# A change to a kernel

A Trainium2 kernel in raw Bass. Each change is traced through the code before it is run; then its result is given, and at the end why.

## The inputs

The reference program's inputs, by name, type and shape:

~~~text
dense_ctx: float32 [1024, 16]
ids: int32 [1024, 32]
tbl_0: float32 [1250, 64]
tbl_1: float32 [12500, 64]
tbl_2: float32 [12500, 64]
tbl_3: float32 [125000, 64]
tbl_4: float32 [125000, 64]
tbl_5: float32 [12500, 64]
tbl_6: float32 [125000, 64]
tbl_7: float32 [1250, 64]
tbl_8: float32 [1000, 64]
tbl_9: float32 [12500, 64]
tbl_10: float32 [1000, 64]
tbl_11: float32 [12500, 64]
tbl_12: float32 [1250, 64]
tbl_13: float32 [1000, 64]
tbl_14: float32 [12500, 64]
tbl_15: float32 [1250, 64]
tbl_16: float32 [1000, 64]
tbl_17: float32 [12500, 64]
tbl_18: float32 [1000, 64]
tbl_19: float32 [1250, 64]
tbl_20: float32 [1250, 64]
tbl_21: float32 [1000, 64]
tbl_22: float32 [1000, 64]
tbl_23: float32 [12500, 64]
tbl_24: float32 [1000, 64]
tbl_25: float32 [1250, 64]
tbl_26: float32 [1250, 64]
tbl_27: float32 [1250, 64]
tbl_28: float32 [1000, 64]
tbl_29: float32 [1000, 64]
tbl_30: float32 [1000, 64]
tbl_31: float32 [1000, 64]
W_top1: float32 [208, 512]
b_top1: float32 [512]
W_top2: float32 [512, 256]
b_top2: float32 [256]
W_top3: float32 [256, 1]
L0_rec_W1: float32 [128, 1024]
L0_rec_b1: float32 [128]
L0_rec_W2: float32 [128, 2048]
L0_rec_b2: float32 [128]
~~~

## The kernel

This version passes the check below.

~~~python
import concourse.bass as bass
from concourse import mybir
from contextlib import ExitStack
B = 1024
F = 32
D = 64
O = 128
H = 64
DENSE = 16
HID1, HID2 = 512, 256
M1, M2 = HID1 // 128, HID2 // 128
P = 128
CB = 8
N = CB * D
CHUNKS = B // CB
PAIRS = CHUNKS // 2
BT = B // P
GS = P // F
PAIR_GATHERS = 2 * CB // GS
ROW = B * D + 1024
SH = P // F
HALF = F // 2
REM = 2 * HALF
K1 = HALF // SH
K2 = F // SH - K1
A2 = H // F
T_NEAR = A2 * K1
T_SPLIT = T_NEAR + K2
U = 6
def build_dlrm(nc, a):
    fp32 = mybir.dt.float32
    fp32r = mybir.dt.float32r
    i32 = mybir.dt.int32
    ALU = mybir.AluOpType
    ACT = mybir.ActivationFunctionType
    ctx = ExitStack()
    with ctx:
        def sb(name, shape, dt=fp32):
            return ctx.enter_context(nc.sbuf_tensor(name, shape, dt))
        def ps(name, shape):
            return ctx.enter_context(nc.psum_tensor(name, shape, fp32))
        def sem(name):
            return ctx.enter_context(nc.semaphore(name))
        emb = nc.dram_tensor("emb_rows", [2 * F, ROW], fp32, kind="Internal")
        ids_n = sb("ids_n", [PAIRS, GS, PAIR_GATHERS, F], i32)
        ids_f = sb("ids_f", [PAIRS, PAIR_GATHERS, F * GS])
        table_row = sb("table_row", [P, 1])
        idx_all = sb("idx_all", [P, PAIR_GATHERS, PAIRS], i32)
        idx = [sb(f"idx_{s}", [P, PAIR_GATHERS], i32) for s in range(3)]
        gathered = [sb(f"gathered_{s}", [P, PAIR_GATHERS, D]) for s in range(3)]
        ident = sb("ident", [P, P])
        bias1 = sb("bias1", [P, 1])
        bias2 = sb("bias2", [P, 1])
        w1T = sb("w1T", [P, K1, O])
        w1remT = sb("w1remT", [3 * REM, 2, O], fp32r)
        w2T = sb("w2T", [P, K2, O])
        w2hi = sb("w2hi", [P, T_SPLIT, O], fp32r)
        w2lo = sb("w2lo", [P, T_SPLIT, O], fp32r)
        w16hi = sb("w16hi", [P, HALF], fp32r)
        h0 = [sb(f"h0_{s}", [P, N]) for s in range(2)]
        near = [sb(f"near_{s}", [P, K1, N]) for s in range(3)]
        far = [sb(f"far_{s}", [P, K2, N]) for s in range(2)]
        rem_a = sb("rem_a", [REM, N])
        rem_b = sb("rem_b", [REM, N])
        rem_prod = sb("rem_prod", [REM, N])
        rem_parts = sb("rem_parts", [3 * REM, N], fp32r)
        prod1 = sb("prod1", [P, K1, N])
        x1 = sb("x1", [H, N])
        x1rep = sb("x1rep", [P, A2, N])
        pnear = sb("pnear", [P, A2, K1, N])
        pfar = sb("pfar", [P, A2, K2, N])
        phi = sb("phi", [P, T_SPLIT, N], fp32r)
        plo = sb("plo", [P, T_SPLIT, N], fp32r)
        z1 = sb("z1", [P, B])
        z2 = sb("z2", [P, B])
        dense_n = sb("dense_n", [P, BT, DENSE])
        wt1a = sb("wt1a", [P, HID1])
        wt1b = sb("wt1b", [P, HID1])
        wt2 = sb("wt2", [P, HID1 // P, HID2])
        wt3 = sb("wt3", [P, HID2 // P])
        bt1 = sb("bt1", [P, HID1 // P])
        bt2 = sb("bt2", [P, HID2 // P])
        y = sb("y", [1, B])
        acc1 = [ps(f"acc1_{s}", [P, N]) for s in range(2)]
        acc2 = [ps(f"acc2_{s}", [P, N]) for s in range(2)]
        x1p = [ps(f"x1p_{s}", [P, A2 * N]) for s in range(2)]
        tp = [x1p[1][:, h * N:(h + 1) * N] for h in range(2)]
        top_acc = [acc1[0], acc1[1], tp[0], tp[1]]
        w1n = near[2][:, 0:2, :].rearrange("o a n -> o (a n)")
        w1rem = [near[2][:, 2, 3 * REM * u:3 * REM * (u + 1)] for u in range(2)]
        w2n = far[1][:, :, :].rearrange("o a n -> o (a n)")
        w1wide = prod1[:, :, :].rearrange("o a n -> o (a n)")
        w2wide = pnear[:, :, :, :].rearrange("o a k n -> o (a k n)")
        w2staged = pfar[:, 0, :, :]
        w1staged = pfar[:, 1, 0, :]
        hid1 = [pnear[:, 0, :, :], pnear[:, 1, :, :]]
        hid2 = [prod1[:, 2 * h:2 * h + 2, :] for h in range(2)]
        w1_in = sem("w1_in")
        w2_in = sem("w2_in")
        small_in = sem("small_in")
        top_in = sem("top_in")
        ids_in = sem("ids_in")
        ids_float = sem("ids_float")
        ids_turned = sem("ids_turned")
        idx_all_ready = sem("idx_all_ready")
        idx_ready = sem("idx_ready")
        lookups_begun = sem("lookups_begun")
        rows_gathered = [sem(f"rows_gathered_{s}") for s in range(3)]
        emb_stored = sem("emb_stored")
        top_zero = sem("top_zero")
        ident_zero = sem("ident_zero")
        ident_ready = sem("ident_ready")
        w1_step = sem("w1_step")
        w1_staged = sem("w1_staged")
        w1_second = sem("w1_second")
        w2_wide = sem("w2_wide")
        w2_second = sem("w2_second")
        far_staged = sem("far_staged")
        near_staged = sem("near_staged")
        part_hi = sem("part_hi")
        tp_filled = sem("tp_filled")
        tp_copied = sem("tp_copied")
        near_in = [sem(f"near_in_{s}") for s in range(3)]
        far_in = [sem(f"far_in_{s}") for s in range(2)]
        x1rep_in = sem("x1rep_in")
        x1p_ready = sem("x1p_ready")
        rem_in = sem("rem_in")
        rem_prod_ready = sem("rem_prod_ready")
        rem_hi_ready = sem("rem_hi_ready")
        rem_lo_ready = sem("rem_lo_ready")
        stores_begun = sem("stores_begun")
        copies_begun = sem("copies_begun")
        p1_ready = sem("p1_ready")
        pnear_ready = sem("pnear_ready")
        pfar_ready = sem("pfar_ready")
        hi_near_ready = sem("hi_near_ready")
        hi_far_ready = sem("hi_far_ready")
        lo_near_ready = sem("lo_near_ready")
        lo_far_ready = sem("lo_far_ready")
        hi_near_used = sem("hi_near_used")
        far_used = sem("far_used")
        lo_used = sem("lo_used")
        acc1_ready = sem("acc1_ready")
        acc2_ready = sem("acc2_ready")
        x1_ready = sem("x1_ready")
        z1_ready = sem("z1_ready")
        z2_ready = sem("z2_ready")
        dense_placed = sem("dense_placed")
        top_mm = sem("top_mm")
        top_ready = sem("top_ready")
        y_mm = sem("y_mm")
        y_ready = sem("y_ready")
        y_stored = sem("y_stored")
        GATHERS = 16 * PAIR_GATHERS
        STORES = 16 * 2
        LOADS = 16 * (1 + K1)
        SMALL_DMAS = 3
        TOP_DMAS = 7
        def diagonals(wide, shift, row0=0):
            base = wide[:, 64 * row0 + shift:64 * row0 + shift + 1]
            return bass.AP(base.tensor, base.offset, [list(base.ap[0]), [SH, K1], [65, F], [1, SH]])
        def in_tiles(staged):
            return staged.rearrange("o (k i q) -> o k i q", k=K1, i=F)
        def columns(staged):
            return [staged[:, k * P:(k + 1) * P] for k in range(K1)]
        def flat(t):
            return t.rearrange("p k o -> p (k o)")
        W1_TURN = (columns(w1staged), P)
        REM_TURN = (w1rem, 3 * REM)
        FAR_TURNS = [(columns(w2staged[:, h, :]), P) for h in range(A2)]
        NEAR_TURNS = [(columns(w2staged[:, A2 + h, :]), P) for h in range(A2)]
        DENSE_TURNS = [([dense_n[:, 4 * h + t, :] for t in range(4)], DENSE) for h in range(2)]
        N_TURNS = 2 + len(FAR_TURNS) + len(NEAR_TURNS) + len(DENSE_TURNS)
        def software_pipeline(eng, step):
            for c in range(U):
                step(c, 0, c, c)
            turns = CHUNKS // U - 1
            with eng.Fori(1, turns) as turn:
                for u in range(U):
                    step(turn * U + u, turn, u, None)
            for c in range(turns * U, CHUNKS):
                step(c, c // U, c % U, c)
        def within(at, ahead):
            return at is None or at + ahead < CHUNKS
        def begun(at):
            return at is None or at > 0
        block = ctx.enter_context(nc.Block())
        @block.gpsimd
        def _(pool):
            nc.gpsimd.memset(ident[:, :], 0.0).then_inc(ident_zero, 1)
            pool.wait_ge(ident_zero, 1)
            nc.gpsimd.affine_select(out=ident[:, :], in_=ident[:, :], compare_op=ALU.not_equal, fill=1.0,
                                    base=0, pattern=[[-1, P]], channel_multiplier=1).then_inc(ident_ready, 1)
            nc.gpsimd.memset(wt1a[0:H, :], 0.0)
            nc.gpsimd.memset(z1[0:H, :], 0.0).then_inc(top_zero, 1)
            pool.wait_ge(idx_all_ready, 1)
            def place_idx(pair, s):
                nc.gpsimd.tensor_copy(idx[s][:, :].unsqueeze(2), idx_all[:, :, bass.ds(pair, 1)]).then_inc(idx_ready, 1)
                pool.wait_ge(idx_ready, pair + 1)
                pool.sem_inc(lookups_begun, 1)
            def gather(g, s):
                nc.gpsimd.indirect_dma_start(
                    out=gathered[s][:, g, :], out_offset=None, in_=a["tables"],
                    in_offset=bass.IndirectOffsetOnAxis(ap=idx[s][:, g:g + 1], axis=0)).then_inc(rows_gathered[s], 16)
            def remainder_products(pair):
                pool.wait_ge(rem_in, 32 * pair + 32)
                pool.wait_ge(rem_lo_ready, pair)
                nc.gpsimd.tensor_tensor(rem_prod[:, :], rem_a[:, :], rem_b[:, :], ALU.mult).then_inc(rem_prod_ready, 1)
            for pair in range(3):
                place_idx(pair, pair)
                for g in range(PAIR_GATHERS):
                    gather(g, pair)
            def step(c, turn, u, at):
                pair, odd = turn * (U // 2) + u // 2, u % 2
                if within(at, 2):
                    pool.wait_ge(acc1_ready, c + 2)
                    pool.wait_ge(near_in[(u + 2) % 3], LOADS * (turn * (U // 3)) + LOADS * ((u + 2) // 3 + 1))
                    nc.gpsimd.tensor_tensor(prod1[:, :, :], near[(u + 2) % 3][:, :, :],
                                            h0[odd][:, :].unsqueeze(1).to_broadcast([P, K1, N]), ALU.mult
                                            ).then_inc(p1_ready, 1)
                if odd and within(at, 3):
                    remainder_products(pair + 2)
                if not odd and within(at, 2):
                    pool.wait_ge(rem_hi_ready, pair + 2)
                    pool.wait_ge(p1_ready, c + 3)
                    nc.gpsimd.tensor_tensor(rem_parts[2 * REM:3 * REM, :], rem_prod[:, :],
                                            rem_parts[0:REM, :].bitcast(fp32), ALU.subtract).then_inc(rem_lo_ready, 1)
                    pool.wait_ge(rem_lo_ready, pair + 2)
                if within(at, 7 - odd):
                    if not odd:
                        pool.wait_ge(emb_stored, STORES * pair + STORES)
                        place_idx(pair + 3, u // 2)
                    for g in range(2 * odd, 2 * odd + 2):
                        gather(g, u // 2)
            remainder_products(1)
            software_pipeline(pool, step)
        @block.sync
        def _(sp):
            sp.dma_start(ids_n[:, :, :, :], a["ids"].rearrange("(r q g) f -> r q g f", q=GS, g=PAIR_GATHERS)
                         ).then_inc(ids_in, 16)
            sp.dma_start(table_row[:, :], a["table_rows"]).then_inc(ids_in, 16)
            sp.dma_start(w1n, a["L0_rec_W1"]).then_inc(w1_in, 16)
            sp.dma_start(w2n, a["L0_rec_W2"]).then_inc(w2_in, 16)
            sp.dma_start(bias1[:, :], a["L0_rec_b1"].rearrange("(p one) -> p one", one=1)).then_inc(small_in, 16)
            sp.dma_start(bias2[:, :], a["L0_rec_b2"].rearrange("(p one) -> p one", one=1)).then_inc(small_in, 16)
            sp.dma_start(dense_n[:, :, :], a["dense_ctx"].rearrange("(t p) c -> p t c", p=P)).then_inc(small_in, 16)
            def load_near(col, s2, s3):
                sp.dma_start(h0[s2][:, :], bass.AP(emb, col, [[ROW, F], [0, SH], [1, N]])).then_inc(near_in[s3], 16)
                for k in range(K1):
                    src = bass.AP(emb, SH * k * ROW + col, [[ROW, F], [ROW, SH], [1, N]])
                    sp.dma_start(near[s3][:, k, :], src).then_inc(near_in[s3], 16)
            def load_far(col, s):
                for k in range(K2):
                    src = bass.AP(emb, SH * (K1 + k) * ROW + col, [[ROW, F], [ROW, SH], [1, N]])
                    sp.dma_start(far[s][:, k, :], src).then_inc(far_in[s], 16)
            def load_rem(col):
                for t, f0 in ((rem_a, 0), (rem_b, HALF)):
                    src = bass.AP(emb, f0 * ROW + col, [[ROW, HALF], [N, 2], [1, N]])
                    sp.dma_start(t[:, :], src).then_inc(rem_in, 16)
            def replicate_x1():
                for h in range(A2):
                    src = x1[F * h:F * (h + 1), :].unsqueeze(1).to_broadcast([F, SH, N])
                    sp.dma_start(x1rep[:, h, :], src).then_inc(x1rep_in, 16)
            def store_rows(pair, s, fills):
                sp.wait_ge(rows_gathered[s], GATHERS * fills)
                sp.sem_inc(stores_begun, 1)
                for f0 in (0, F):
                    dst = bass.AP(emb, f0 * ROW + pair * (2 * N), [[ROW, F], [PAIR_GATHERS * D, GS], [1, PAIR_GATHERS * D]])
                    sp.dma_start(dst, gathered[s][:, :, :]).then_inc(emb_stored, 16)
            store_rows(0, 0, 1)
            sp.wait_ge(emb_stored, STORES)
            load_rem(0)
            load_near(0, 0, 0)
            load_far(0, 0)
            load_near(N, 1, 1)
            store_rows(1, 1, 1)
            sp.wait_ge(x1_ready, 1)
            replicate_x1()
            sp.wait_ge(w2_wide, 1)
            sp.wait_ge(w2_second, 1)
            load_far(N, 1)
            sp.wait_ge(emb_stored, 2 * STORES)
            sp.wait_ge(rem_prod_ready, 1)
            load_rem(2 * N)
            sp.wait_ge(tp_copied, 2)
            sp.wait_ge(p1_ready, 1)
            load_near(2 * N, 0, 2)
            sp.wait_ge(top_zero, 1)
            sp.dma_start(wt1a[0:DENSE, :], a["W_top1"][2 * O - H:2 * O - H + DENSE, :]).then_inc(top_in, 16)
            sp.dma_start(wt1a[H:P, :], a["W_top1"][0:O - H, :]).then_inc(top_in, 16)
            sp.dma_start(wt1b[:, :], a["W_top1"][O - H:2 * O - H, :]).then_inc(top_in, 16)
            sp.dma_start(wt2[:, :, :], a["W_top2"].rearrange("(k p) n -> p k n", p=P)).then_inc(top_in, 16)
            with nc.allow_non_contiguous_dma(reason="short columns of biases"):
                sp.dma_start(wt3[:, :], a["W_top3"].rearrange("(k p) one -> p (k one)", p=P)).then_inc(top_in, 16)
                sp.dma_start(bt1[:, :], a["b_top1"].rearrange("(k p) -> p k", p=P)).then_inc(top_in, 16)
                sp.dma_start(bt2[:, :], a["b_top2"].rearrange("(k p) -> p k", p=P)).then_inc(top_in, 16)
            def step(c, turn, u, at):
                pair, odd = turn * (U // 2) + u // 2, u % 2
                if within(at, 1):
                    sp.wait_ge(x1_ready, c + 2)
                    sp.sem_inc(copies_begun, 1)
                    sp.wait_ge(x1p_ready, c + 1)
                    replicate_x1()
                if odd and within(at, 3):
                    sp.wait_ge(emb_stored, STORES * pair + 3 * STORES)
                    sp.wait_ge(rem_prod_ready, pair + 2)
                    load_rem((c + 3) * N)
                if within(at, 3):
                    sp.wait_ge(pnear_ready, c + 1)
                    sp.wait_ge(p1_ready, c + 2)
                    load_near((c + 3) * N, 1 - odd, u % 3)
                if within(at, 2):
                    sp.wait_ge(pfar_ready, c + 1)
                    load_far((c + 2) * N, odd)
                if not odd and within(at, 5):
                    store_rows(pair + 2, (u // 2 + 2) % 3, turn + (u // 2 + 2) // 3 + 1)
            software_pipeline(sp, step)
            sp.wait_ge(y_ready, 2)
            sp.dma_start(a["out"].rearrange("b one -> one b"), y[:, :]).then_inc(y_stored, 16)
            sp.wait_ge(y_stored, 16)
        @block.vector
        def _(dve):
            dve.wait_ge(ids_in, 32)
            nc.vector.tensor_copy(ids_f[:, :, :].rearrange("r g (f q) -> r g f q", q=GS),
                                  ids_n[:, :, :, :].rearrange("r q g f -> r g f q")).then_inc(ids_float, 1)
            dve.wait_ge(ids_turned, 1)
            nc.vector.tensor_scalar(idx_all[:, :, :], tp[0][:, 0:PAIR_GATHERS * PAIRS].rearrange(
                "p (g r) -> p g r", g=PAIR_GATHERS), table_row[:, :], None, ALU.add).then_inc(idx_all_ready, 1)
            dve.wait_ge(w1_in, 16)
            w1im = w1n.rearrange("o (i m) -> o i m", i=F)
            w1mi = w1n.rearrange("o (m i) -> o i m", i=F)
            wide1 = w1wide.rearrange("o (i m) -> o i m", m=2 * F)
            nc.vector.tensor_tensor(wide1[:, :, 0:F], w1im, w1mi, ALU.add)
            nc.vector.tensor_tensor(wide1[:, :, F:2 * F], w1im, w1mi, ALU.add)
            for u in range(2):
                last = nc.vector.memset(w1rem[u], 0.0)
            last.then_inc(w1_step, 1)
            dve.wait_ge(w1_step, 1)
            nc.vector.tensor_copy(w1wide[:, 0:65 * (F - 1) + 1:65], w1n[:, 0:(F + 1) * (F - 1) + 1:F + 1]).then_inc(w1_step, 1)
            w16 = w1wide[:, HALF:HALF + 65 * (HALF - 1) + 1:65]
            nc.vector.tensor_copy(w16hi[:, :], w16).then_inc(w1_step, 1)
            dve.wait_ge(w1_step, 3)
            nc.vector.tensor_copy(in_tiles(w1staged), diagonals(w1wide, 0)).then_inc(w1_staged, 1)
            for u in range(2):
                hi0, lo1, hi2 = (w1rem[u][:, b * REM + u:(b + 1) * REM:2] for b in range(3))
                nc.vector.tensor_copy(hi0, w16hi[:, :].bitcast(fp32))
                nc.vector.tensor_tensor(lo1, w16, w16hi[:, :].bitcast(fp32), ALU.subtract)
                last = nc.vector.tensor_copy(hi2, w16hi[:, :].bitcast(fp32))
            last.then_inc(w1_second, 1)
            dve.wait_ge(w2_in, 16)
            wide2 = w2wide.rearrange("o (h m) -> o h m", m=2 * F)
            nc.vector.tensor_copy(wide2[:, :, 0:F], w2n.rearrange("o (h m) -> o h m", m=F)).then_inc(w2_wide, 1)
            dve.wait_ge(w2_wide, 1)
            dve.wait_ge(w2_second, 1)
            for h in range(A2):
                last = nc.vector.tensor_copy(in_tiles(w2staged[:, h, :]), diagonals(w2wide, SH * K1, F * h))
            last.then_inc(far_staged, 1)
            dve.wait_ge(tp_filled, 1)
            nc.vector.tensor_copy(flat(w1T[:, :, :]), tp[0][:, 0:K1 * P]).then_inc(tp_copied, 1)
            dve.wait_ge(tp_filled, 2)
            nc.vector.tensor_copy(flat(w1remT[:, :, :]), tp[1][0:3 * REM, 0:2 * P]).then_inc(tp_copied, 1)
            dve.wait_ge(tp_filled, 3)
            nc.vector.tensor_copy(flat(w2T[:, :, :]), tp[0][:, :]).then_inc(tp_copied, 1)
            for h in range(T_SPLIT // K1):
                hi, lo = (flat(w[:, K1 * h:K1 * (h + 1), :]) for w in (w2hi, w2lo))
                dve.wait_ge(tp_filled, 4 + h)
                nc.vector.tensor_copy(hi, tp[1 - h % 2][:, :]).then_inc(part_hi, 1)
                dve.wait_ge(part_hi, h + 1)
                nc.vector.tensor_tensor(lo, tp[1 - h % 2][:, :], hi.bitcast(fp32), ALU.subtract).then_inc(tp_copied, 1)
            dve.wait_ge(top_zero, 1)
            for h in range(2):
                dve.wait_ge(tp_filled, 7 + h)
                last = nc.vector.tensor_copy(z1[0:DENSE, h * N:(h + 1) * N], tp[h][0:DENSE, :])
                last.then_inc(tp_copied, 1)
            last = None
            def products1(s):
                dve.wait_ge(near_in[s], LOADS)
                nc.vector.tensor_tensor(prod1[:, :, :], near[s][:, :, :],
                                        h0[s][:, :].unsqueeze(1).to_broadcast([P, K1, N]), ALU.mult).then_inc(p1_ready, 1)
            dve.wait_ge(rem_in, 32)
            nc.vector.tensor_tensor(rem_prod[:, :], rem_a[:, :], rem_b[:, :], ALU.mult).then_inc(rem_prod_ready, 1)
            dve.wait_ge(rem_hi_ready, 1)
            nc.vector.tensor_tensor(rem_parts[2 * REM:3 * REM, :], rem_prod[:, :],
                                    rem_parts[0:REM, :].bitcast(fp32), ALU.subtract).then_inc(rem_lo_ready, 1)
            products1(0)
            dve.wait_ge(acc1_ready, 1)
            products1(1)
            def products2(out, h0part, s, k):
                return nc.vector.tensor_tensor(
                    out, h0part.unsqueeze(1).to_broadcast([P, A2, k, N]),
                    x1p[s][:, :].rearrange("p (a n) -> p a n", a=A2).unsqueeze(2).to_broadcast([P, A2, k, N]), ALU.mult)
            def low(parts, whole):
                return nc.vector.tensor_tensor(plo[:, parts, :], whole.rearrange("p a k n -> p (a k) n"),
                                               phi[:, parts, :].bitcast(fp32), ALU.subtract)
            def step(c, turn, u, at):
                odd = u % 2
                dve.wait_ge(x1p_ready, c + 1)
                dve.wait_ge(near_in[u % 3], LOADS * (turn * (U // 3)) + LOADS * (u // 3 + 1))
                if begun(at):
                    dve.wait_ge(lo_near_ready, c)
                products2(pnear[:, :, :, :], near[u % 3][:, :, :], odd, K1).then_inc(pnear_ready, 1)
                dve.wait_ge(far_in[odd], 16 * K2 * (turn * (U // 2)) + 16 * K2 * (u // 2 + 1))
                if begun(at):
                    dve.wait_ge(lo_far_ready, c)
                    dve.wait_ge(far_used, c)
                products2(pfar[:, :, :, :], far[odd][:, :, :], odd, K2).then_inc(pfar_ready, 1)
                dve.wait_ge(hi_near_ready, c + 1)
                if begun(at):
                    dve.wait_ge(lo_used, c)
                low(slice(0, T_NEAR), pnear[:, :, :, :]).then_inc(lo_near_ready, 1)
                dve.wait_ge(hi_far_ready, c + 1)
                low(slice(T_NEAR, T_SPLIT), pfar[:, 0:1, :, :]).then_inc(lo_far_ready, 1)
            software_pipeline(dve, step)
        @block.tensor
        def _(pe):
            pe.wait_ge(ident_ready, 1)
            pe.wait_ge(ids_float, 1)
            for g in range(PAIR_GATHERS):
                mm = nc.tensor.transpose(tp[0][:, g * PAIRS:(g + 1) * PAIRS], ids_f[:, g, :],
                                         ident[0:PAIRS, 0:PAIRS])
            mm.then_inc(ids_turned, 1)
            pe.wait_ge(idx_all_ready, 1)
            def turn(n, sources, rows):
                if n >= 2:
                    pe.wait_ge(tp_copied, n - 1)
                for k, src in enumerate(sources):
                    mm = nc.tensor.transpose(tp[n % 2][0:rows, k * P:(k + 1) * P], src, ident[:, :])
                mm.then_inc(tp_filled, 1)
            pe.wait_ge(w1_staged, 1)
            turn(0, *W1_TURN)
            pe.wait_ge(w1_second, 1)
            turn(1, *REM_TURN)
            pe.wait_ge(far_staged, 1)
            turn(2, *FAR_TURNS[1])
            pe.wait_ge(near_staged, 1)
            for h in range(A2):
                turn(3 + h, *NEAR_TURNS[h])
            turn(5, *FAR_TURNS[0])
            pe.wait_ge(small_in, 16 * SMALL_DMAS)
            for h in range(2):
                turn(6 + h, *DENSE_TURNS[h])
            def layer1(s):
                for k in range(K1):
                    nc.tensor.matmul(acc1[s][:, :], w1T[:, k, :], prod1[:, k, :], start=(k == 0), stop=False)
                nc.tensor.matmul(acc1[s][:, :], w1remT[:, s, :], rem_parts[:, :],
                                 start=False, stop=True).then_inc(acc1_ready, 1)
            def high(s, parts):
                for t in parts:
                    nc.tensor.matmul(acc2[s][:, :], w2lo[:, t, :], phi[:, t, :], start=(t == 0), stop=False)
                    mm = nc.tensor.matmul(acc2[s][:, :], w2hi[:, t, :], phi[:, t, :], start=False, stop=(t == T_SPLIT - 1))
                return mm
            def low(s, parts):
                for t in parts:
                    mm = nc.tensor.matmul(acc2[s][:, :], w2hi[:, t, :], plo[:, t, :], start=False, stop=False)
                return mm
            def whole(s):
                for k in range(K2):
                    mm = nc.tensor.matmul(acc2[s][:, :], w2T[:, k, :], pfar[:, 1, k, :], start=False, stop=False)
                return mm
            pe.wait_ge(rem_lo_ready, 1)
            for c in range(2):
                pe.wait_ge(p1_ready, c + 1)
                layer1(c)
            def step(c, turn, u, at):
                pair, odd = turn * (U // 2) + u // 2, u % 2
                pe.wait_ge(hi_near_ready, c + 1)
                if at is None or at >= 2:
                    pe.wait_ge(z2_ready, c - 1)
                high(odd, range(0, T_NEAR)).then_inc(hi_near_used, 1)
                if within(at, 2):
                    pe.wait_ge(p1_ready, c + 3)
                    pe.wait_ge(rem_lo_ready, pair + 2)
                    pe.wait_ge(z1_ready, c + 1)
                    layer1(odd)
                pe.wait_ge(pfar_ready, c + 1)
                whole(odd).then_inc(far_used, 1)
                pe.wait_ge(lo_near_ready, c + 1)
                low(odd, range(0, T_NEAR))
                pe.wait_ge(lo_far_ready, c + 1)
                low(odd, range(T_NEAR, T_SPLIT)).then_inc(lo_used, 1)
                pe.wait_ge(hi_far_ready, c + 1)
                high(odd, range(T_NEAR, T_SPLIT)).then_inc(acc2_ready, 1)
            software_pipeline(pe, step)
            pe.wait_ge(top_in, 16 * TOP_DMAS)
            pe.wait_ge(tp_copied, N_TURNS)
            pe.wait_ge(z1_ready, CHUNKS)
            for h in range(2):
                cols = slice(h * N, (h + 1) * N)
                pe.wait_ge(z2_ready, (h + 1) * CHUNKS // 2)
                for m in range(M1):
                    n, mc = h * M1 + m, slice(m * P, (m + 1) * P)
                    if n >= len(top_acc):
                        pe.wait_ge(top_ready, n - len(top_acc) + 1)
                    acc = top_acc[n % len(top_acc)]
                    nc.tensor.matmul(acc[:, :], wt1a[:, mc], z1[:, cols], start=True, stop=False)
                    nc.tensor.matmul(acc[:, :], wt1b[:, mc], z2[:, cols], start=False, stop=True).then_inc(top_mm, 1)
            for h in range(2):
                for m in range(M2):
                    n = 2 * M1 + h * M2 + m
                    pe.wait_ge(top_ready, max((h + 1) * M1, n - len(top_acc) + 1))
                    for k in range(M1):
                        mm = nc.tensor.matmul(top_acc[n % len(top_acc)][:, :], wt2[:, k, m * P:(m + 1) * P],
                                              hid1[h][:, k, :], start=(k == 0), stop=(k == M1 - 1))
                    mm.then_inc(top_mm, 1)
            for h in range(2):
                pe.wait_ge(top_ready, 2 * M1 + (h + 1) * M2)
                for k in range(M2):
                    mm = nc.tensor.matmul(acc2[h][0:1, :], wt3[:, k:k + 1], hid2[h][:, k, :],
                                          start=(k == 0), stop=(k == M2 - 1))
                mm.then_inc(y_mm, 1)
        @block.scalar
        def _(act):
            def relu_sums(acc, bias, rows, z, c, ready):
                for b in range(CB):
                    cols = slice(b * D, (b + 1) * D)
                    ins = nc.scalar.activation(acc[rows, cols], acc[rows, cols], ACT.Relu, bias=bias[rows, :],
                                               accum_out=z[rows, bass.ds(c * CB + b, 1)])
                ins.then_inc(ready, 1)
            def hidden1(s):
                nc.scalar.activation(x1[:, :], acc1[s][0:H, :], ACT.Relu, bias=bias1[0:H, :]).then_inc(x1_ready, 1)
            def direct1(c, s):
                relu_sums(acc1[s], bias1, slice(H, P), z1, c, z1_ready)
            def direct2(c, s):
                act.wait_ge(acc2_ready, c + 1)
                relu_sums(acc2[s], bias2, slice(0, P), z2, c, z2_ready)
            def remainder_hi(pair):
                act.wait_ge(rem_prod_ready, pair + 1)
                nc.scalar.copy(rem_parts[0:REM, :], rem_prod[:, :])
                nc.scalar.copy(rem_parts[REM:2 * REM, :], rem_prod[:, :]).then_inc(rem_hi_ready, 1)
            act.wait_ge(ident_ready, 1)
            nc.scalar.activation(y[0:1, 0:1], ident[0:1, 0:1], ACT.Relu)
            act.wait_ge(w2_in, 16)
            nc.scalar.copy(w2wide.rearrange("o (h m) -> o h m", m=2 * F)[:, :, F:2 * F],
                           w2n.rearrange("o (h m) -> o h m", m=F)).then_inc(w2_second, 1)
            act.wait_ge(w2_second, 1)
            act.wait_ge(w2_wide, 1)
            for h in range(A2):
                last = nc.scalar.copy(in_tiles(w2staged[:, A2 + h, :]), diagonals(w2wide, 0, F * h))
            last.then_inc(near_staged, 1)
            remainder_hi(0)
            act.wait_ge(small_in, 16 * SMALL_DMAS)
            act.wait_ge(acc1_ready, 1)
            hidden1(0)
            direct1(0, 0)
            def copy_x1rep(s):
                nc.scalar.copy(x1p[s][:, :], x1rep[:, :, :].rearrange("p a n -> p (a n)")).then_inc(x1p_ready, 1)
            act.wait_ge(x1rep_in, 16 * A2)
            copy_x1rep(0)
            def step(c, turn, u, at):
                pair, odd = turn * (U // 2) + u // 2, u % 2
                if within(at, 1):
                    act.wait_ge(acc1_ready, c + 2)
                    act.wait_ge(x1rep_in, 16 * A2 * c + 16 * A2)
                    hidden1(1 - odd)
                if not odd and within(at, 2):
                    remainder_hi(pair + 1)
                act.wait_ge(pnear_ready, c + 1)
                if begun(at):
                    act.wait_ge(hi_near_used, c)
                nc.scalar.copy(phi[:, 0:T_NEAR, :], pnear[:, :, :, :].rearrange("p a k n -> p (a k) n")).then_inc(hi_near_ready, 1)
                if within(at, 1):
                    act.wait_ge(x1rep_in, 16 * A2 * c + 32 * A2)
                    if begun(at):
                        act.wait_ge(pfar_ready, c)
                    else:
                        act.wait_ge(tp_copied, N_TURNS)
                    copy_x1rep(1 - odd)
                act.wait_ge(pfar_ready, c + 1)
                if begun(at):
                    act.wait_ge(acc2_ready, c)
                nc.scalar.copy(phi[:, T_NEAR:T_SPLIT, :], pfar[:, 0, :, :]).then_inc(hi_far_ready, 1)
                if begun(at):
                    direct2(c - 1, 1 - odd)
                if within(at, 1):
                    direct1(c + 1, 1 - odd)
            software_pipeline(act, step)
            direct2(CHUNKS - 1, 1)
            act.wait_ge(top_in, 16 * TOP_DMAS)
            for layer, (ms, bias, hid) in enumerate(((M1, bt1, hid1), (M2, bt2, hid2))):
                for h in range(2):
                    for m in range(ms):
                        n = layer * 2 * M1 + h * ms + m
                        act.wait_ge(top_mm, n + 1)
                        nc.scalar.activation(hid[h][:, m, :], top_acc[n % len(top_acc)][:, :], ACT.Relu,
                                             bias=bias[:, m:m + 1]).then_inc(top_ready, 1)
            for h in range(2):
                act.wait_ge(y_mm, h + 1)
                nc.scalar.copy(y[0:1, h * N:(h + 1) * N], acc2[h][0:1, :]).then_inc(y_ready, 1)
def kernel(**inputs):
    import numpy as _np
    import concourse.bacc as _bacc
    from concourse import mybir as _mybir
    from concourse.bass_utils import run_bass_kernel_spmd as _run
    nc = _bacc.Bacc("TRN2", target_bir_lowering=False, num_devices=1)
    tables = [_np.asarray(inputs.pop(f"tbl_{f}")) for f in range(F)]
    first_row = _np.cumsum([0] + [t.shape[0] for t in tables[:-1]])
    inputs["tables"] = _np.concatenate(tables, axis=0)
    inputs["table_rows"] = _np.repeat(first_row.astype(_np.float32), GS)[:, None]
    arrays, aps = {}, {}
    for name, value in inputs.items():
        v = _np.ascontiguousarray(value)
        arrays[f"in_{name}"] = v
        aps[name] = nc.dram_tensor(f"in_{name}", v.shape, _mybir.dt.from_np(v.dtype), kind="ExternalInput").ap()
    aps["out"] = nc.dram_tensor("out_y", (B, 1), _mybir.dt.float32, kind="ExternalOutput").ap()
    build_dlrm(nc, aps)
    r = _run(nc, [arrays], core_ids=[0])
    return r.results[0]["out_y"]
~~~

## The check

Each version is built for the chip and then run in the instruction-level simulator with its race detector on. The run must end, and the outputs must be finite and agree with the reference within bounds. A version can fail by a data race, a semaphore race, a deadlock, NaN or inf, wrong values, a read of memory that it has not written, or a refusal by the build. The simulator fills memory that was never written with NaN and refuses most reads of bytes that still belong to an earlier tile.

## Change 1, to the kernel above

~~~diff
--- before.py
+++ after.py
@@ -25,7 +25,9 @@
 K2 = F // SH - K1
 A2 = H // F
 T_NEAR = A2 * K1
-T_SPLIT = T_NEAR + K2
+T_DMA = 2
+T_SPLIT = T_NEAR + K2 + 1
+T_WHOLE = T_NEAR + A2 * K2 - T_SPLIT
 U = 6
 def build_dlrm(nc, a):
     fp32 = mybir.dt.float32
@@ -53,7 +55,7 @@
         bias2 = sb("bias2", [P, 1])
         w1T = sb("w1T", [P, K1, O])
         w1remT = sb("w1remT", [3 * REM, 2, O], fp32r)
-        w2T = sb("w2T", [P, K2, O])
+        w2T = sb("w2T", [P, T_WHOLE, O])
         w2hi = sb("w2hi", [P, T_SPLIT, O], fp32r)
         w2lo = sb("w2lo", [P, T_SPLIT, O], fp32r)
         w16hi = sb("w16hi", [P, HALF], fp32r)
@@ -64,7 +66,7 @@
         rem_b = sb("rem_b", [REM, N])
         rem_prod = sb("rem_prod", [REM, N])
         rem_parts = sb("rem_parts", [3 * REM, N], fp32r)
-        prod1 = sb("prod1", [P, K1, N])
+        prod1 = [sb(f"prod1_{s}", [P, K1, N]) for s in range(2)]
         x1 = sb("x1", [H, N])
         x1rep = sb("x1rep", [P, A2, N])
         pnear = sb("pnear", [P, A2, K1, N])
@@ -89,12 +91,12 @@
         w1n = near[2][:, 0:2, :].rearrange("o a n -> o (a n)")
         w1rem = [near[2][:, 2, 3 * REM * u:3 * REM * (u + 1)] for u in range(2)]
         w2n = far[1][:, :, :].rearrange("o a n -> o (a n)")
-        w1wide = prod1[:, :, :].rearrange("o a n -> o (a n)")
+        w1wide = prod1[0][:, :, :].rearrange("o a n -> o (a n)")
         w2wide = pnear[:, :, :, :].rearrange("o a k n -> o (a k n)")
         w2staged = pfar[:, 0, :, :]
         w1staged = pfar[:, 1, 0, :]
         hid1 = [pnear[:, 0, :, :], pnear[:, 1, :, :]]
-        hid2 = [prod1[:, 2 * h:2 * h + 2, :] for h in range(2)]
+        hid2 = [prod1[0][:, 2 * h:2 * h + 2, :] for h in range(2)]
         w1_in = sem("w1_in")
         w2_in = sem("w2_in")
         small_in = sem("small_in")
@@ -133,6 +135,11 @@
         p1_ready = sem("p1_ready")
         pnear_ready = sem("pnear_ready")
         pfar_ready = sem("pfar_ready")
+        hi_dma_ready = sem("hi_dma_ready")
+        minus_ready = sem("minus_ready")
+        lo_begun = sem("lo_begun")
+        lo_dma_in = sem("lo_dma_in")
+        lo_dma_used = sem("lo_dma_used")
         hi_near_ready = sem("hi_near_ready")
         hi_far_ready = sem("hi_far_ready")
         lo_near_ready = sem("lo_near_ready")
@@ -206,6 +213,11 @@
                 pool.wait_ge(rem_in, 32 * pair + 32)
                 pool.wait_ge(rem_lo_ready, pair)
                 nc.gpsimd.tensor_tensor(rem_prod[:, :], rem_a[:, :], rem_b[:, :], ALU.mult).then_inc(rem_prod_ready, 1)
+            def low_parts(c):
+                pool.wait_ge(minus_ready, c + 1)
+                pool.sem_inc(lo_begun, 1)
+                nc.gpsimd.dma_start(plo[:, 0:T_DMA, :], pnear[:, 0, 0:T_DMA, :], accum_op=ALU.add
+                                    ).then_inc(lo_dma_in, 16)
             for pair in range(3):
                 place_idx(pair, pair)
                 for g in range(PAIR_GATHERS):
@@ -213,11 +225,12 @@
             def step(c, turn, u, at):
                 pair, odd = turn * (U // 2) + u // 2, u % 2
                 if within(at, 2):
-                    pool.wait_ge(acc1_ready, c + 2)
+                    pool.wait_ge(acc1_ready, c + 1 if begun(at) else 2)
                     pool.wait_ge(near_in[(u + 2) % 3], LOADS * (turn * (U // 3)) + LOADS * ((u + 2) // 3 + 1))
-                    nc.gpsimd.tensor_tensor(prod1[:, :, :], near[(u + 2) % 3][:, :, :],
+                    nc.gpsimd.tensor_tensor(prod1[odd][:, :, :], near[(u + 2) % 3][:, :, :],
                                             h0[odd][:, :].unsqueeze(1).to_broadcast([P, K1, N]), ALU.mult
                                             ).then_inc(p1_ready, 1)
+                low_parts(c)
                 if odd and within(at, 3):
                     remainder_products(pair + 2)
                 if not odd and within(at, 2):
@@ -301,19 +314,20 @@
                     sp.sem_inc(copies_begun, 1)
                     sp.wait_ge(x1p_ready, c + 1)
                     replicate_x1()
-                if odd and within(at, 3):
-                    sp.wait_ge(emb_stored, STORES * pair + 3 * STORES)
-                    sp.wait_ge(rem_prod_ready, pair + 2)
-                    load_rem((c + 3) * N)
                 if within(at, 3):
                     sp.wait_ge(pnear_ready, c + 1)
                     sp.wait_ge(p1_ready, c + 2)
                     load_near((c + 3) * N, 1 - odd, u % 3)
+                if not odd and within(at, 5):
+                    store_rows(pair + 2, (u // 2 + 2) % 3, turn + (u // 2 + 2) // 3 + 1)
                 if within(at, 2):
                     sp.wait_ge(pfar_ready, c + 1)
                     load_far((c + 2) * N, odd)
                 if not odd and within(at, 5):
-                    store_rows(pair + 2, (u // 2 + 2) % 3, turn + (u // 2 + 2) // 3 + 1)
+                    sp.wait_ge(emb_stored, STORES * pair + 3 * STORES)
+                    sp.sem_inc(stores_begun, 1)
+                    sp.wait_ge(rem_prod_ready, pair + 2)
+                    load_rem((c + 4) * N)
             software_pipeline(sp, step)
             sp.wait_ge(y_ready, 2)
             sp.dma_start(a["out"].rearrange("b one -> one b"), y[:, :]).then_inc(y_stored, 16)
@@ -359,14 +373,18 @@
             nc.vector.tensor_copy(flat(w1T[:, :, :]), tp[0][:, 0:K1 * P]).then_inc(tp_copied, 1)
             dve.wait_ge(tp_filled, 2)
             nc.vector.tensor_copy(flat(w1remT[:, :, :]), tp[1][0:3 * REM, 0:2 * P]).then_inc(tp_copied, 1)
-            dve.wait_ge(tp_filled, 3)
-            nc.vector.tensor_copy(flat(w2T[:, :, :]), tp[0][:, :]).then_inc(tp_copied, 1)
-            for h in range(T_SPLIT // K1):
-                hi, lo = (flat(w[:, K1 * h:K1 * (h + 1), :]) for w in (w2hi, w2lo))
-                dve.wait_ge(tp_filled, 4 + h)
-                nc.vector.tensor_copy(hi, tp[1 - h % 2][:, :]).then_inc(part_hi, 1)
-                dve.wait_ge(part_hi, h + 1)
-                nc.vector.tensor_tensor(lo, tp[1 - h % 2][:, :], hi.bitcast(fp32), ALU.subtract).then_inc(tp_copied, 1)
+            T_FAR = T_NEAR + K2
+            for n, tiles in enumerate((range(T_FAR, T_SPLIT), range(0, K1), range(K1, T_NEAR), range(T_NEAR, T_FAR))):
+                turned = tp[n % 2][:, 0:len(tiles) * O]
+                dve.wait_ge(tp_filled, 3 + n)
+                if n == 0:
+                    last = nc.vector.tensor_copy(flat(w2T[:, :, :]), tp[0][:, len(tiles) * O:K2 * O])
+                if tiles:
+                    hi, lo = (flat(w[:, tiles.start:tiles.stop, :]) for w in (w2hi, w2lo))
+                    nc.vector.tensor_copy(hi, turned).then_inc(part_hi, 1)
+                    dve.wait_ge(part_hi, n + 1)
+                    last = nc.vector.tensor_tensor(lo, turned, hi.bitcast(fp32), ALU.subtract)
+                last.then_inc(tp_copied, 1)
             dve.wait_ge(top_zero, 1)
             for h in range(2):
                 dve.wait_ge(tp_filled, 7 + h)
@@ -375,7 +393,7 @@
             last = None
             def products1(s):
                 dve.wait_ge(near_in[s], LOADS)
-                nc.vector.tensor_tensor(prod1[:, :, :], near[s][:, :, :],
+                nc.vector.tensor_tensor(prod1[s][:, :, :], near[s][:, :, :],
                                         h0[s][:, :].unsqueeze(1).to_broadcast([P, K1, N]), ALU.mult).then_inc(p1_ready, 1)
             dve.wait_ge(rem_in, 32)
             nc.vector.tensor_tensor(rem_prod[:, :], rem_a[:, :], rem_b[:, :], ALU.mult).then_inc(rem_prod_ready, 1)
@@ -383,14 +401,13 @@
             nc.vector.tensor_tensor(rem_parts[2 * REM:3 * REM, :], rem_prod[:, :],
                                     rem_parts[0:REM, :].bitcast(fp32), ALU.subtract).then_inc(rem_lo_ready, 1)
             products1(0)
-            dve.wait_ge(acc1_ready, 1)
             products1(1)
             def products2(out, h0part, s, k):
                 return nc.vector.tensor_tensor(
                     out, h0part.unsqueeze(1).to_broadcast([P, A2, k, N]),
                     x1p[s][:, :].rearrange("p (a n) -> p a n", a=A2).unsqueeze(2).to_broadcast([P, A2, k, N]), ALU.mult)
             def low(parts, whole):
-                return nc.vector.tensor_tensor(plo[:, parts, :], whole.rearrange("p a k n -> p (a k) n"),
+                return nc.vector.tensor_tensor(plo[:, parts, :], whole,
                                                phi[:, parts, :].bitcast(fp32), ALU.subtract)
             def step(c, turn, u, at):
                 odd = u % 2
@@ -398,6 +415,7 @@
                 dve.wait_ge(near_in[u % 3], LOADS * (turn * (U // 3)) + LOADS * (u // 3 + 1))
                 if begun(at):
                     dve.wait_ge(lo_near_ready, c)
+                    dve.wait_ge(lo_dma_in, 16 * c)
                 products2(pnear[:, :, :, :], near[u % 3][:, :, :], odd, K1).then_inc(pnear_ready, 1)
                 dve.wait_ge(far_in[odd], 16 * K2 * (turn * (U // 2)) + 16 * K2 * (u // 2 + 1))
                 if begun(at):
@@ -407,9 +425,9 @@
                 dve.wait_ge(hi_near_ready, c + 1)
                 if begun(at):
                     dve.wait_ge(lo_used, c)
-                low(slice(0, T_NEAR), pnear[:, :, :, :]).then_inc(lo_near_ready, 1)
+                low(slice(T_DMA, T_NEAR), pnear[:, :, :, :].rearrange("p a k n -> p (a k) n")[:, T_DMA:T_NEAR, :]).then_inc(lo_near_ready, 1)
                 dve.wait_ge(hi_far_ready, c + 1)
-                low(slice(T_NEAR, T_SPLIT), pfar[:, 0:1, :, :]).then_inc(lo_far_ready, 1)
+                low(slice(T_NEAR, T_SPLIT), pfar[:, :, :, :].rearrange("p a k n -> p (a k) n")[:, 0:T_SPLIT - T_NEAR, :]).then_inc(lo_far_ready, 1)
             software_pipeline(dve, step)
         @block.tensor
         def _(pe):
@@ -441,7 +459,7 @@
                 turn(6 + h, *DENSE_TURNS[h])
             def layer1(s):
                 for k in range(K1):
-                    nc.tensor.matmul(acc1[s][:, :], w1T[:, k, :], prod1[:, k, :], start=(k == 0), stop=False)
+                    nc.tensor.matmul(acc1[s][:, :], w1T[:, k, :], prod1[s][:, k, :], start=(k == 0), stop=False)
                 nc.tensor.matmul(acc1[s][:, :], w1remT[:, s, :], rem_parts[:, :],
                                  start=False, stop=True).then_inc(acc1_ready, 1)
             def high(s, parts):
@@ -454,8 +472,8 @@
                     mm = nc.tensor.matmul(acc2[s][:, :], w2hi[:, t, :], plo[:, t, :], start=False, stop=False)
                 return mm
             def whole(s):
-                for k in range(K2):
-                    mm = nc.tensor.matmul(acc2[s][:, :], w2T[:, k, :], pfar[:, 1, k, :], start=False, stop=False)
+                for k in range(T_WHOLE):
+                    mm = nc.tensor.matmul(acc2[s][:, :], w2T[:, k, :], pfar[:, 1, K2 - T_WHOLE + k, :], start=False, stop=False)
                 return mm
             pe.wait_ge(rem_lo_ready, 1)
             for c in range(2):
@@ -463,10 +481,12 @@
                 layer1(c)
             def step(c, turn, u, at):
                 pair, odd = turn * (U // 2) + u // 2, u % 2
-                pe.wait_ge(hi_near_ready, c + 1)
+                pe.wait_ge(hi_dma_ready, c + 1)
                 if at is None or at >= 2:
                     pe.wait_ge(z2_ready, c - 1)
-                high(odd, range(0, T_NEAR)).then_inc(hi_near_used, 1)
+                high(odd, range(0, T_DMA))
+                pe.wait_ge(hi_near_ready, c + 1)
+                high(odd, range(T_DMA, T_NEAR)).then_inc(hi_near_used, 1)
                 if within(at, 2):
                     pe.wait_ge(p1_ready, c + 3)
                     pe.wait_ge(rem_lo_ready, pair + 2)
@@ -474,8 +494,10 @@
                     layer1(odd)
                 pe.wait_ge(pfar_ready, c + 1)
                 whole(odd).then_inc(far_used, 1)
+                pe.wait_ge(lo_dma_in, 16 * c + 16)
+                low(odd, range(0, T_DMA)).then_inc(lo_dma_used, 1)
                 pe.wait_ge(lo_near_ready, c + 1)
-                low(odd, range(0, T_NEAR))
+                low(odd, range(T_DMA, T_NEAR))
                 pe.wait_ge(lo_far_ready, c + 1)
                 low(odd, range(T_NEAR, T_SPLIT)).then_inc(lo_used, 1)
                 pe.wait_ge(hi_far_ready, c + 1)
@@ -557,7 +579,12 @@
                 act.wait_ge(pnear_ready, c + 1)
                 if begun(at):
                     act.wait_ge(hi_near_used, c)
-                nc.scalar.copy(phi[:, 0:T_NEAR, :], pnear[:, :, :, :].rearrange("p a k n -> p (a k) n")).then_inc(hi_near_ready, 1)
+                products = pnear[:, :, :, :].rearrange("p a k n -> p (a k) n")
+                nc.scalar.copy(phi[:, 0:T_DMA, :], products[:, 0:T_DMA, :]).then_inc(hi_dma_ready, 1)
+                if begun(at):
+                    act.wait_ge(lo_dma_used, c)
+                nc.scalar.activation(plo[:, 0:T_DMA, :], products[:, 0:T_DMA, :], ACT.Copy, scale=-1.0).then_inc(minus_ready, 1)
+                nc.scalar.copy(phi[:, T_DMA:T_NEAR, :], products[:, T_DMA:T_NEAR, :]).then_inc(hi_near_ready, 1)
                 if within(at, 1):
                     act.wait_ge(x1rep_in, 16 * A2 * c + 32 * A2)
                     if begun(at):
@@ -568,7 +595,7 @@
                 act.wait_ge(pfar_ready, c + 1)
                 if begun(at):
                     act.wait_ge(acc2_ready, c)
-                nc.scalar.copy(phi[:, T_NEAR:T_SPLIT, :], pfar[:, 0, :, :]).then_inc(hi_far_ready, 1)
+                nc.scalar.copy(phi[:, T_NEAR:T_SPLIT, :], pfar[:, :, :, :].rearrange("p a k n -> p (a k) n")[:, 0:T_SPLIT - T_NEAR, :]).then_inc(hi_far_ready, 1)
                 if begun(at):
                     direct2(c - 1, 1 - odd)
                 if within(at, 1):
~~~

### Trace

1. The hunks, in order.
   - Constants: T_DMA=2, T_SPLIT=8+4+1=13, T_WHOLE=8+8-13=3.
   - Buffers: w2T has 3 tiles, w2hi/w2lo/phi/plo have 13, and prod1 is a pair. w1wide and hid2 alias prod1[0].
   - Five new semaphores.
   - Pool: `low_parts` is an accumulating DMA, the `acc1_ready` wait is c+1, and the target is prod1[odd].
   - SP: `store_rows` comes earlier; `load_rem` moves to even steps.
   - DVE: new weight-split loop, `acc1_ready` wait removed, `lo_dma_in` wait added, `low` slices changed.
   - PE: prod1[s], 3 whole tiles, high and low parts split at T_DMA.
   - ACT: phi[0:2], minus into plo[0:2], phi[2:8], then phi[8:13].

2. Space in bytes per partition.
   - ids_n, ids_f, table_row, idx_all, idx: 5172. With gathered 3072, ident 512 and biases 8: 8764.
   - w1T 2048, w1remT 1024, w2T 1536, w2hi/w2lo 13312, w16hi 64: 26748.
   - h0 4096, near 24576, far 16384, four rem buffers 8192: 79996.
   - prod1 16384, x1 2048, x1rep 4096, pnear 16384, pfar 16384: 135292.
   - phi and plo 53248: 188540. z1/z2 8192, dense_n 512, wt1a/wt1b/wt2 8192, small columns 32, y 4096: 209564.
   - The Trainium skill's SBUF page gives about 208 KiB usable. The margin is about 3,200, more than padding of the few small tensors needs. PSUM is unchanged.

3. Weight turns. Turn 2 puts FAR_TURNS[1] in tp[0]. At n=0, tiles=range(12,13), `turned`=tp[0][:,0:128], w2T takes columns 128:512, and w2hi/w2lo[12] take the first tile. n=1 reads tp[1] (turn 3, near 0) into 0..3; n=2 reads tp[0] (turn 4) into 4..7; n=3 reads tp[1] (turn 5, far 0) into 8..11. The waits `tp_filled, 3 + n` are 3..6 and part_hi goes 1..4. tp_copied goes 2 to 6, then 8=N_TURNS. Turn 7 waits for tp_copied 6, so PE sees all weights before its loop. The flattened pfar index 4 is (a=1,k=0), matching tile 12; `whole` reads pfar[:,1,1..3], matching w2T 0..2. All 16 products are covered once.

4. Is the new DMA legal and correct in value? It is issued from Pool, and the Trainium skill's DMA page ties accumulation and casting to SWDGE; pnear fp32 into plo fp32r is such a cast. Both sides are SBUF, 128 partitions, 1024 contiguous elements, with partitions in dim 0. ACT first stores -x rounded as fp32r, which is -hi; adding x gives x-hi, the same low part as DVE's subtraction. Source products[:,0:2] is pnear[:,0,0:2], so the indices agree.

5. Is that DMA ordered on every side? ACT writes plo[0:2] and raises minus_ready; Pool waits c+1. PE waits `lo_dma_in, 16 * c + 16` and raises lo_dma_used. ACT waits lo_dma_used c before the next minus. Thus DMA c+1 cannot start before all 16 increments of DMA c were seen: at c=0 the wait is 16, at c=60 it is 976, at c=127 it is 2048. No two DMAs share the count in flight. The accumulate's read and write have no concurrent access to plo[0:2], since DVE now writes only 2:13. For pnear, DVE waits lo_dma_in 16*c and lo_near_ready c before overwriting. ACT's reads precede hi_near_ready, which DVE's low waits for.

6. phi and the far parts. ACT rewrites phi[0:8] after pnear_ready c+1, behind lo_near_ready c, and hi_near_used c. PE reads 0:2 after hi_dma_ready and 2:8 after hi_near_ready. phi[8:13] waits pfar_ready c+1 (behind lo_far_ready c) and acc2_ready c. PE's `start` remains at t=0 and `stop` at t=12, the last matmul issued. acc2's reuse wait z2_ready still precedes the first high.

7. Does prod1 lose protection? Pool at step c writes prod1[c%2] for chunk c+2; its previous reader is layer1(c), whose completion is acc1_ready c+1. At c=0 the wait is 2, so both DVE increments of p1_ready precede Pool's first: no mixed count. DVE's removed wait protected the single prod1; products1(1) now writes prod1[1], untouched before. w1wide's readers in prod1[0] are earlier DVE work, and products1(0) follows behind DVE's tp_filled waits, met only by PE's turns 0 and 1, which stand behind w1_staged and w1_second.

8. Does the weaker Pool wait expose rem_parts? At even c Pool writes its last third after rem_hi_ready pair+2. ACT raises that after hidden1's wait acc1_ready c+2, so layer1(c+1) has read the old parts. This closes through ACT.

9. Moved SP loads. At c=0: store pair 2, then emb_stored 96, rem_prod_ready 2, `load_rem(4N)`, pair 2. At c=1, load_near(4N) follows the 96 wait from c=0. At c=60 (pair 30) the wait is 1056, covering pair 32 for load_rem(64N) and load_near(64N) at c=61. At c=122 pair 63 is stored, awaited at 2048, and loaded; c=123 loads chunk 126. Chunk 3 at c=0 rests on the initial wait 64. rem_a/rem_b are reused after the pair+1 product. Each store completes before the next is issued, so partial counts cannot mix.

10. Can it stall? Pool step c needs ACT's minus(c), which needs PE step c-1 through lo_dma_used, and that needs Pool's low_parts(c-1). PE step c-1 before that needs p1_ready c+2, issued by Pool before low_parts(c-1), and for even c-1 rem_lo, issued by Pool after low_parts(c-1). The latter needs minus(c-1) and remainder_hi, both before ACT's step c. SP's even store needs gathers from Pool step c-1, whose remainder product needs SP step c-2. Pool step c needs near chunk c+2 from SP step c-1. Every chain falls to an earlier step; at c=0 minus has no use wait and the preamble supplies pair 1.

11. The end. low_parts runs for 126 and 127 without a guard, matching PE and ACT. hid1 over pnear is written after top_mm, behind PE's lo_dma_in 2048 and lo_near_ready 128. hid2 over prod1[0] follows layer1(126), read long before.

12. No fault was found. The riskiest access is the accumulating DMA into plo[0:2], closed by `pe.wait_ge(lo_dma_in, 16 * c + 16)` and ACT's wait on lo_dma_used. The remaining doubt is how the builder takes accumulate with an fp32r destination and the margin of about 3,200 bytes. The forecast is a pass.

Verdict before the run: it passes the check (chance of passing: 83 in 100).

### Result

The version passed the check. It also gave the right result on a Trainium2 chip.

## Why change 1 passed

A near version failed with a semaphore race:

~~~text
SemaphoreRace: Pool (I-110) increments semaphore 140:p1_ready from 2 to 3 and is not ordered after PE (I-1637)'s wait for it >= 2, which can be met by DVE (I-1252) (incremented it to 2) and also by this update: on hardware the wait may pass after either.
~~~

From that version to this one:

~~~diff
--- before.py
+++ after.py
@@ -226,5 +226,5 @@
                 pair, odd = turn * (U // 2) + u // 2, u % 2
                 if within(at, 2):
-                    pool.wait_ge(acc1_ready, c + 1)
+                    pool.wait_ge(acc1_ready, c + 1 if begun(at) else 2)
                     pool.wait_ge(near_in[(u + 2) % 3], LOADS * (turn * (U // 3)) + LOADS * ((u + 2) // 3 + 1))
                     nc.gpsimd.tensor_tensor(prod1[odd][:, :, :], near[(u + 2) % 3][:, :, :],
~~~

The change loosens two waits. DVE no longer waits for `acc1_ready` 1 between its two products; that wait had protected the single `prod1`. Pool's wait weakens from `c + 2` to `c + 1`; its value of 2 at c = 0 is what had kept `p1_ready` in order. For the buffers alone, `c + 1` is enough: at c = 0 Pool writes `prod1[0]`, whose reader `layer1(0)` gives `acc1_ready` 1.

The count needs more. With wait 1, Pool's first product could increment `p1_ready` before or after DVE's `products1(1)`, and PE's preamble wait for 2 could be met by either. PE might then run `layer1(1)` on an unfinished `prod1[1]`. SP's preamble `load_near(2 * N, 0, 2)` waits only for `p1_ready` 1, so it does not close the gap. The near version's message names this: Pool increments from 2 to 3, unordered after PE's wait for >= 2, which DVE or Pool could meet.

`c + 1 if begun(at) else 2` makes Pool's first increment follow `layer1(1)`, which stands behind PE's wait for 2. Later increments come from Pool alone. The rule, that an increment which a wait does not count, but which could also meet it in place of one that it counts, must be ordered after that wait or after the increments that it counts, fits the message.

The accumulating DMA holds through `lo_dma_in`, `minus_ready` and `lo_dma_used`.

The trace in hindsight. The forecast was right. Step 7 decided it: "At c=0 the wait is 2, so both DVE increments of p1_ready precede Pool's first". It leaves implicit that `acc1_ready` 2 comes from `layer1(1)`, issued after PE's wait for `p1_ready` 2.

The recount gives 209564 bytes and a margin of about 3,200; `lo_dma_in` 976 at c = 60 and 2048 at c = 127; `emb_stored` 1056 at c = 60 and 2048 at c = 122; `tp_copied` 6, then 8.

The result settles both doubts of step 12: the build took the accumulate into an fp32r destination, and the buffers fit. The chip run also gave right values. Step 12 called the DMA the riskiest access; the near failure lay at the preamble count instead, which step 7 had closed.

To carry over. When a product buffer is doubled and the waits guarding its reuse are loosened, check separately, for each wait on the shared ready count, that every increment it does not count is still ordered after the wait or after the increments it counts, above all where the preamble's producer hands over to the loop's.
